# A change to a kernel

A Trainium2 kernel in Tile. Each change is traced through the code before it is run; then its result is given, and at the end why.

## The inputs

From the reference program:

~~~python
kernel_name = 'mk_hybrid_d1_jaxref_r8_52dbc0'
~~~

The reference program's inputs, by name, type and shape:

~~~text
L0_attn_a_x: float32 [4, 1024, 128]
L0_attn_a_Wq: float32 [128, 128]
L0_attn_a_Wk: float32 [128, 128]
L0_attn_a_Wv: float32 [128, 128]
L0_attn_a_Wo: float32 [128, 128]
L0_attn_b_ln_g: float32 [128]
L0_attn_b_ln_b: float32 [128]
L0_attn_b_W_in: float32 [128, 512]
L0_attn_b_conv_w: float32 [256, 4]
L0_attn_b_conv_b: float32 [256]
L0_attn_b_W_xp: float32 [256, 40]
L0_attn_b_W_dt: float32 [8, 256]
L0_attn_b_b_dt: float32 [256]
L0_attn_b_A_log: float32 [256, 16]
L0_attn_b_D_param: float32 [256]
L0_attn_b_W_out: float32 [256, 128]
L0_attn_b_res_scale: float32 [1]
L0_ffn_k0: bool [256, 512]
L0_ffn_k1: bool [512, 512]
L0_ffn_k2: bool [512, 128]
L0_ffn_s0: float32 []
L0_ffn_s1: float32 []
L0_ffn_s2: float32 []
~~~

## The kernel

This version passes the check below. Parts that the changes do not touch are left out, as marked.

~~~python
from contextlib import ExitStack, contextmanager
from itertools import chain
import concourse.bass as bass
import concourse.tile as tile
from concourse import bass_utils, mybir
from concourse._compat import with_exitstack
F32 = mybir.dt.float32
BF16 = mybir.dt.bfloat16
I32 = mybir.dt.int32
U8 = mybir.dt.uint8
F32R = mybir.dt.float32r
AF = mybir.ActivationFunctionType
ALU = mybir.AluOpType
AX = mybir.AxisListType
PSUM = bass.MemoryType.PSUM
P = 128
B, T, C = 4, 1024, 128
NP = B // 2
R = 64
NT = T // R
H, HD = 16, 8
W = 32
SCALE = HD**-0.5
NEG = -1.0e30
EPS = 1e-5
FF = 512
E, N, DC, DR = 256, 16, 4, 8
NH = E // P
CH = 512
@with_exitstack
def hybrid_kernel(ctx: ExitStack, tc: tile.TileContext, x, Wq, Wk, Wv, Wo, ln_g, ln_b, W_in, conv_w,
# ... lines 32 to 34 left out
    class InOrder:
        def __init__(self, engine):
            self.engine = engine
        def __getattr__(self, name):
            def issue(*args, **kwargs):
                ins = getattr(self.engine, name)(*args, **kwargs)
                return tc.keep_in_program_order(ins) if keep else ins
            return issue
    ve, te, sc, gp = (InOrder(e) for e in (nc.vector, nc.tensor, nc.scalar, nc.gpsimd))
    const = ctx.enter_context(tc.tile_pool(name="const", bufs=1))
    xpool = ctx.enter_context(tc.tile_pool(name="xpool", bufs=1))
    small = ctx.enter_context(tc.tile_pool(name="small", bufs=4))
    dram = ctx.enter_context(tc.tile_pool(name="dram", bufs=1, space=bass.MemoryType.DRAM))
    pools = []
    def bank(name):
        return pools[-1].tile([P, CH], F32, tag="ps", name=name)
    @contextmanager
    def banks(n):
        with tc.tile_pool(name=f"psum{len(pools)}", bufs=n, space=PSUM) as pool:
            pools.append(pool)
            yield
            pools.pop()
    xs = []
    for bp in range(NP):
        t = xpool.tile([P, NT, C], F32, tag=f"x{bp}", name=f"x{bp}")
        xs.append(t)
    def load_x(bp, cs, second):
        for c in cs:
            for b2 in range(2):
                (second if b2 else nc.sync).dma_start(
                    xs[bp][b2 * R : (b2 + 1) * R, 4 * c : 4 * c + 4, :],
                    x[2 * bp + b2].rearrange("(m r) c -> r m c", r=R)[:, 4 * c : 4 * c + 4, :],
                )
    ident = const.tile([P, P], F32, name="ident")
    prev_mask = const.tile([P, W], I32, name="prev_mask")
    own_t = const.tile([P, W], F32, name="own_t")
    prev_t = const.tile([P, W], F32, name="prev_t")
    HB = H // 2
    head_of = const.tile([P, HB], F32, name="head_of")
    k0s = const.tile([P, 2, FF], U8, name="k0s")
    k1s = const.tile([P, 4, FF], U8, name="k1s")
    k2s = const.tile([P, 4, C], U8, name="k2s")
    scal = const.tile([P, 4], F32, name="scal")
    def load_mlp():
        for t, k in ((k0s, k0), (k1s, k1), (k2s, k2)):
            nc.sync.dma_start(t, k.rearrange("(i p) f -> p i f", p=P))
        for i, s in enumerate((s0, s1, s2, res_scale)):
            nc.sync.dma_start(scal[:, i : i + 1], s.partition_broadcast(P))
    def tables(stats, scales):
        with tc.tile_pool(name="setup", bufs=1) as setup:
            row = setup.tile([P, P], I32, name="row")
            gp.iota(row, pattern=[[0, P]], base=0, channel_multiplier=1)
            col = setup.tile([P, P], I32, name="col")
# ... lines 88 to 92 left out
            eight = setup.tile([P, HB], I32, name="eight")
# ... lines 94 to 103 left out
    spread_ids = const.tile([P, 2, N], I32, name="spread_ids")
    neg = const.tile([P, 1], F32, name="neg")
    nc.gpsimd.memset(neg, NEG)
    warm = const.tile([P, 1], F32, name="warm")
    minus_half = const.tile([P, 8], F32, name="minus_half")
    nc.gpsimd.memset(minus_half, -0.5)
    one_t = const.tile([P, 1], F32, name="one_t")
    nc.gpsimd.memset(one_t, 1.0)
    among_scans = [False]
    def ln_sums(src, name, soon=False):
        n = src.shape[1]
        st = small.tile([P, n, 6], F32, tag="st", name=f"st_{name}")
        mv = small.tile([P, n, 2], F32, tag="mv", name=f"mv_{name}")
# ... lines 117 to 137 left out
    def ln_stats(src, name, soon):
        n = src.shape[1]
        mv = yield from ln_sums(src, name, soon)
        yield Piece(gp=1.7)
        rs = small.tile([P, 2, n], F32, tag="rs", name=f"rs_{name}")
        gp.tensor_scalar_add(rs[:, 0], mv[:, :, 1], EPS)
        gp.tensor_tensor(rs[:, 0], rs[:, 0], minus_half[:, :n], ALU.pow)
        gp.tensor_scalar_mul(rs[:, 1], mv[:, :, 0], -1.0)
        gp.tensor_mul(rs[:, 1], rs[:, 1], rs[:, 0])
        yield Piece()
        return rs
    def ln_apply(dst, src, scale, bias):
        for i in range(src.shape[1]):
            sc.activation(
                dst[:, i, :], src[:, i, :], AF.Identity, bias=bias[:, i : i + 1], scale=scale[:, i : i + 1]
            )
    def attention(actx):
        wp = actx.enter_context(tc.tile_pool(name="attw", bufs=1))
        ap2 = actx.enter_context(tc.tile_pool(name="att2", bufs=2))
        ap3 = actx.enter_context(tc.tile_pool(name="att3", bufs=3))
        pw = actx.enter_context(tc.tile_pool(name="attps", bufs=1, space=PSUM))
        pr = actx.enter_context(tc.tile_pool(name="attpr", bufs=5, space=PSUM))
        tiles = [(bp, m) for bp in range(NP) for m in range(NT)]
        def spare(name):
            return pr.tile([P, CH], F32, tag="pr", name=name)
        kxs = [wp.tile([P, 4, HB, P], F32, name=f"kx{i}") for i in range(2)]
        VQ = W + 4
        vbs = [wp.tile([P, 16, 4, VQ], F32, name=f"vb{i}") for i in range(2)]
        wqkv = wp.tile([P, 3, C], F32, name="wqkv")
        woT = wp.tile([P, C], F32, name="woT")
        wsrc = ap3.tile([P, 4, C], F32, name="wsrc", tag="prod")
# ... lines 169 to 174 left out
        def weights_in():
            wt = spare("wt")
            for i in range(4):
                te.transpose(wt[:, i * C : (i + 1) * C], wsrc[:, i], ident)
            sc.copy(wqkv.rearrange("p i c -> p (i c)"), wt[:, : 3 * C])
            sc.copy(woT, wt[:, 3 * C :])
        norms, sums = {}, {}
        def stats(cc, tiles_of=range(4)):
            bp, c = divmod(cc, NT // 4)
            if cc not in sums:
                sums[cc] = small.tile([P, 4, 2], F32, tag="mva", name=f"mva{cc}", bufs=2)
            mv = sums[cc]
            for i in tiles_of:
                st = small.tile([P, 6], F32, tag="sta", name=f"sta{cc}_{i}", bufs=2)
                ve.bn_stats(st, xs[bp][:, 4 * c + i, :])
                ve.bn_aggr(mv[:, i, :], st)
        def scales(cc):
            mv = sums.pop(cc)
            rs = norms[cc] = small.tile([P, 2, 4], F32, tag="rsa", name=f"rsa{cc}", bufs=2)
            gp.tensor_scalar_add(rs[:, 0], mv[:, :, 1], EPS)
            gp.tensor_tensor(rs[:, 0], rs[:, 0], minus_half[:, :4], ALU.pow)
            gp.tensor_scalar_mul(rs[:, 1], mv[:, :, 0], -1.0)
            gp.tensor_mul(rs[:, 1], rs[:, 1], rs[:, 0])
# ... lines 198 to 203 left out
        kv = [ap2.tile([P, NT, 2 * C], F32, name=f"kv{bp}", tag="kv") for bp in range(NP)]
        vS = [ap2.tile([P, C, NT], F32, name=f"vS{bp}", tag="vS") for bp in range(NP)]
        prep = {}
        def prep_steps(cc):
            bp, c = divmod(cc, NT // 4)
            yield
            xn = ap2.tile([P, 4, C], F32, name=f"xn{cc}", tag="xn")
# ... lines 211 to 221 left out
            xnT = ap2.tile([P, CH], F32, name=f"xnT{cc}", tag="xnT")
# ... lines 223 to 227 left out
            def project(i):
                pn = spare(f"pn{cc}_{i}")
                te.matmul(
                    pn[:, : 3 * C], xnT[:, i * P : (i + 1) * P], wqkv.rearrange("p i c -> p (i c)"),
                    start=True, stop=True,
                )
                return pn
            qs = ap2.tile([P, 4, C], F32, name=f"qs{cc}", tag="qs")
            def keep_rows(i, pn):
                m = 4 * c + i
                sc.copy(qs[:, i], pn[:, :C])
                sc.copy(kv[bp][:, m], pn[:, C : 3 * C])
                sc.copy(vS[bp][:, :, m], pn[:, 2 * C : 3 * C])
            yield
            kx = kxs[cc % 2]
            qT = ap2.tile([P, CH], F32, name=f"qT{cc}", tag="qT")
# ... lines 244 to 250 left out
            else:
                kT = ap2.tile([P, CH], F32, name=f"kT{cc}", tag="kT")
# ... lines 253 to 267 left out
            vd = dram.tile([4, P, C], F32, name=f"vd{cc}")
            nc.sync.dma_start(vd.rearrange("t p c -> p t c"), kv[bp][:, 4 * c : 4 * c + 4, C:])
            vr = ap2.tile([P, 16, C], F32, name=f"vr{cc}", tag="vr")
# ... lines 271 to 276 left out
        def scores(i):
# ... lines 278 to 281 left out
            ps = psum["s", i] = pw.tile([P, H, 2, W], F32, name=f"ps{i}", tag="ps")
# ... lines 283 to 298 left out
            S[i] = ap2.tile([P, H, W + NT - 1], F32, name=f"S{i}", tag="S")
        def keep_scores(i):
            sc.copy(S[i][:, :, :W], psum["s", i][:, :, 0, :])
        def product(i):
            bp, m = tiles[i]
            if m:
                prods[i] = ap3.tile([P, NT - 1, C], F32, name=f"prod{i}", tag="prod")
                gp.tensor_tensor(
                    prods[i][:, :m], kv[bp][:, :m, :C],
                    prep[i // 4][2][:, i % 4 : i % 4 + 1, :].to_broadcast([P, m, C]), ALU.mult,
                )
# ... lines 310 to 323 left out
        def softmax_scores(i):
            bp, m = tiles[i]
            n = W + m
            s = S[i]
            if m:
                ve.tensor_reduce(
                    s[:, :, W:n].rearrange("p h m -> p m h"),
                    prods.pop(i)[:, :m].rearrange("p m (h d) -> p m h d", h=H), AX.X, ALU.add,
                )
            mx = pw.tile([P, H], F32, name=f"mx{i}", tag="mx")
            ve.tensor_reduce(mx, s[:, :, :n], AX.X, ALU.max)
            ve.tensor_tensor(s[:, :, :n], s[:, :, :n], mx.unsqueeze(2).to_broadcast([P, H, n]), ALU.subtract)
        def softmax_exp(i):
            m = tiles[i][1]
            e = ap3.tile([P, H * (W + NT - 1)], F32, name=f"E{i}", tag="E")
            E[i] = e[:, : H * W], e[:, H * W : H * (W + m)].rearrange("p (h m) -> p h m", h=H)
            s = S.pop(i)
            sc.activation(
                E[i][0].rearrange("p (h k) -> p h k", h=H), s[:, :, :W], AF.Exp, scale=SCALE
            )
            if m:
                sc.activation(E[i][1], s[:, :, W : W + m], AF.Exp, scale=SCALE)
        def strided_products(i):
            bp, m = tiles[i]
            if m:
                prodv[i] = ap3.tile([P, C, NT - 1], F32, name=f"prodv{i}", tag="prod")
                gp.tensor_tensor(
                    prodv[i][:, :, :m].rearrange("p (h d) m -> p h d m", h=H),
                    vS[bp][:, :, :m].rearrange("p (h d) m -> p h d m", h=H),
                    E[i][1].unsqueeze(2).to_broadcast([P, H, HD, m]), ALU.mult,
                )
        def strided(i):
            bp, m = tiles[i]
            sums_of = outs[i] = ap2.tile([P, 4, VQ], F32, name=f"or{i}", tag="or")
            if not m:
                gp.memset(sums_of, 0.0)
            else:
                ve.tensor_reduce(
                    sums_of[:, :, :W], prodv.pop(i)[:, :, :m].rearrange("p (j c) m -> p j c m", j=4), AX.X, ALU.add
                )
                ve.tensor_reduce(
                    sums_of[:, :, W:], E[i][1].rearrange("p (j a) m -> p j a m", j=4), AX.X, ALU.add
                )
        def weights(i):
            e = E[i][0]
            pt = psum["t", i] = spare(f"pt{i}")
            for j in range(4):
                te.transpose(pt[:, j * P : (j + 1) * P], e[:, j * P : (j + 1) * P], ident)
        def weights_own(i):
            eo = ap2.tile([P, 16, W], F32, name=f"eo{i}", tag="eo")
            pt3 = psum["t", i].rearrange("p (a q) -> p a q", q=W)
            ve.tensor_tensor(eo, pt3, own_t.unsqueeze(1).to_broadcast([P, 16, W]), ALU.mult)
            ep = ap2.tile([P, 16, W], F32, name=f"ep{i}", tag="ep")
            ew[i] = eo, ep
        def weights_all(i):
            sc.copy(ew[i][1].rearrange("p a q -> p (a q)"), psum.pop(("t", i)))
        def weights_before(i):
            eo, ep = ew[i]
            gp.tensor_sub(ep, ep, eo)
        def spread_values(cc, heads):
            vr = prep[cc][3]
            for a in heads:
                rows = slice(a * W, (a + 1) * W)
                src = vr[rows].rearrange("k g (j a d) -> k (g j) a d", j=4, d=HD)
                dst = vbs[cc % 2][rows].rearrange("k g j c -> k (g j) c")[:, :, :W]
                dst = dst.rearrange("k j (a d) -> k j a d", d=HD)
                sc.copy(dst[:, :, a], src[:, :, a])
        def values(i):
            bp, m = tiles[i]
            eo, ep = (t.rearrange("p (j g) q -> p j g q", g=4) for t in ew.pop(i))
            def value(g, j):
                k, g = divmod(4 * i + g, 16)
                return vbs[k % 2][:, g, j]
            pa = spare(f"pa{i}")[:, : 4 * VQ]
            psum["a", i] = pa.rearrange("p (j c) -> p j c", j=4)
            te.matmul(
                pa, ident, outs.pop(i).rearrange("p j c -> p (j c)"), start=True, stop=False, skip_group_check=True
            )
            for j in range(4):
# ... lines 403 to 414 left out
        def divide(i):
            pa = psum.pop(("a", i))
            rden = small.tile([P, 4, 4], F32, name=f"rden{i}", tag="rden", bufs=2)
            ve.reciprocal(rden, pa[:, :, W:])
            o = outs[i] = ap2.tile([P, C], F32, name=f"o{i}", tag="o")
            ve.tensor_tensor(
                o.rearrange("p (j a d) -> p j a d", j=4, a=4),
                pa[:, :, :W].rearrange("p j (a d) -> p j a d", a=4),
                rden.unsqueeze(3).to_broadcast([P, 4, 4, HD]), ALU.mult,
            )
        def turn_out(i):
            psum["o", i] = spare(f"po{i}")
            te.transpose(psum["o", i][:, :P], outs.pop(i), ident)
        def keep_out(i):
            outs[i] = ap2.tile([P, P], F32, name=f"oT{i}", tag="oT")
            sc.copy(outs[i], psum.pop(("o", i))[:, :P])
        def project_out(i):
            psum["y", i] = spare(f"py{i}")
            te.matmul(psum["y", i][:, :C], outs.pop(i), woT, start=True, stop=True)
        def residual(i):
            bp, m = tiles[i]
            ve.tensor_add(xs[bp][:, m, :], xs[bp][:, m, :], psum.pop(("y", i))[:, :C])
        LEAD = 7
        starts = {(3 if cc == 1 else 4 * cc) - LEAD: cc for cc in range(len(tiles) // 4)}
        preps = []
        last = len(tiles)
        for i in range(-LEAD, last + 5):
            def at(k, stage):
                if 0 <= i + k < last:
                    stage(i + k)
# ... lines 445 to 469 left out
            for p in preps:
                next(p, None)
            at(-4, turn_out)
            at(-3, values)
            at(-4, keep_out)
            for p in preps:
                next(p, None)
            cc, step = divmod(i + LEAD, 4)
            if cc + 2 < last // 4:
                stats(cc + 2, range(step, step + 1))
                if step == 3:
                    scales(cc + 2)
# ... lines 482 to 488 left out
    class Piece:
        def __init__(self, banks=0, evict=False, same=False, ready=None, urgent=False, lump=False, loose=False, **us):
            self.banks, self.us, self.evict, self.same, self.ready = banks, us, evict, same, ready
            self.loose = loose
            self.urgent, self.lump = urgent, lump
        def hurries(self):
            return self.urgent() if callable(self.urgent) else self.urgent
    def fill(us, banks=1, ready=None, **more):
        return Piece(banks, pe=us, ready=ready, **more)
    def more(us):
        return Piece(pe=us, same=True)
    def urgent(**us):
        return Piece(urgent=True, **us)
    def evict(lump=False, **us):
        return Piece(evict=True, lump=lump, **us)
    class Work:
        def __init__(self, pieces):
            self.pieces = pieces
            self.held = 0
            self.since = 0.0
            self.count = 0
            self.next = next(pieces, None)
        def run(self):
            self.held = self.next.banks + (0 if self.next.evict else self.held)
            self.count += 1
            self.next = next(self.pieces, None)
        def may(self):
            return self.next is not None and (self.next.ready is None or self.next.ready())
    def weave(*works):
        while any(w.next for w in works):
            for w in works:
                if w.may():
                    w.run()
    fw = ctx.enter_context(tc.tile_pool(name="ffnw", bufs=1))
    fx = ctx.enter_context(tc.tile_pool(name="ffnx", bufs=2))
    with tc.tile_pool(name="kload", bufs=1) as kl:
        sign = fw.tile([P, 2], F32, name="sign")
        below = fw.tile([P, 2], F32, name="below")
# ... lines 527 to 529 left out
        total = fw.tile([P, 1], F32, name="total")
# ... lines 531 to 534 left out
        twice = fw.tile([P, 2], F32, name="twice")
        ve.tensor_scalar_mul(twice, sign, 2.0)
        w0 = fw.tile([P, FF], F32R, name="w0")
        diff = kl.tile([P, FF], F32, name="diff")
        ve.tensor_sub(diff, k0s[:, 0], k0s[:, 1])
        ve.tensor_scalar_mul(w0, diff, twice[:, 0:1])
        w1 = fw.tile([P, 4, FF], F32R, name="w1")
        ve.tensor_scalar(w1, k1s, twice[:, 1:2], sign[:, 1:2], ALU.mult, ALU.subtract)
        w2 = fw.tile([P, 4, C], F32R, name="w2")
        ve.tensor_scalar(w2, k2s, 2.0, -1.0, ALU.mult, ALU.add)
    waste = fw.tile([P, C], F32, name="waste")
    fed = set()
    CT = NT // 4
    HALF = CT // 2
    h1_free = [True]
    def mlp(u, tiles, split, pool, lane, own=None, soon=False, hasty=False, stats=None):
        nt = tiles.shape[1]
        cols = nt * C
        parts = 2 if split else 1
        kind = F32R if split else F32
        def wt(w):
            return w if split else w.bitcast(F32)
        def empty(dsts, srcs, relu):
            n = len(srcs)
            yield Piece(n if split else 0, evict=True, sc=0.57 * n, same=soon or hasty)
            for dst, bk in zip(dsts, srcs):
                if relu:
                    sc.activation(dst[:, 0], bk, AF.Relu)
                else:
                    sc.copy(dst[:, 0], bk)
            if split:
                yield evict(ve=0.68 * n)
                for dst, bk in zip(dsts, srcs):
# ... lines 568 to 570 left out
                    else:
                        ve.tensor_sub(dst[:, 1], bk, high)
        if stats is None:
            stats = yield from ln_stats(tiles, f"f{u}", soon)
        yield Piece(sc=1.6)
        xn = fx.tile([P, nt, C], F32, name=f"fxn{u}", tag=f"fxn{lane}", bufs=1)
        ln_apply(xn, tiles, stats[:, 0], stats[:, 1])
        yield fill(0.8)
        tp = bank(f"ftp{u}")[:, :cols]
        for i in range(nt):
            te.transpose(tp[:, i * P : (i + 1) * P], xn[:, i, :], ident)
        xnT = pool.tile([P, 2, cols], kind, name=f"fxnT{u}", tag=f"fxnT{lane}")
        yield from empty([xnT], [tp], False)
        for f0 in (0, 2):
            yield fill(1.1 if split else 1.8, 2, ready=(lambda: own or h1_free[0]) if f0 == 0 else None, loose=f0 == 2)
            if f0 == 0:
                if own:
                    h1 = own(u)
                else:
                    h1 = pool.tile([P, 4, 2, cols], kind, name=f"h1{u}", tag="h1")
                    h1 = [h1[:, f] for f in range(4)]
                    h1_free[0] = False
                h2 = pool.tile([P, 4, cols], F32, name=f"h2{u}", tag=f"h2{lane}")
            pf = [bank(f"pf{u}_{f0 + f}")[:, :cols] for f in range(2)]
            for f in range(2):
                w = wt(w0[:, (f0 + f) * P : (f0 + f + 1) * P])
                for s in range(parts):
                    te.matmul(pf[f], w, xnT[:, s], start=s == 0, stop=s == parts - 1)
            yield from empty(h1[f0 : f0 + 2], pf, True)
        for f0 in (0, 2):
            yield fill(2.05 if split else 1.8, 2, loose=f0 == 2)
            pg = [bank(f"pg{u}_{f0 + f}")[:, :cols] for f in range(2)]
            for f in range(2):
                for i in range(4):
                    if (i == 0 and f) or (i == 2 and not split):
                        yield more(2.05 if split else 1.8)
                    w = wt(w1[:, i, (f0 + f) * P : (f0 + f + 1) * P])
                    for s in range(parts):
                        te.matmul(pg[f], w, h1[i][:, s], start=i + s == 0, stop=i == 3 and s == parts - 1)
            yield evict(sc=1.2)
            for f in range(2):
                sc.activation(h2[:, f0 + f], pg[f], AF.Relu)
        if not own:
            h1_free[0] = True
        for i in range(nt):
            if i == 0:
                yield fill(2.0)
                po = bank(f"pfo{u}")[:, :cols]
            elif i == 2:
                yield more(2.0)
            for f in range(4):
                te.matmul(
                    po[:, i * C : (i + 1) * C], h2[:, f, i * P : (i + 1) * P], w2[:, f].bitcast(F32),
                    start=f == 0, stop=f == 3,
                )
        yield evict(ve=0.7)
        xc = tiles.rearrange("p m c -> p (m c)")
        ve.scalar_tensor_tensor(xc, po, total, xc, ALU.mult, ALU.add)
    def early(bp, c, *args):
        yield from mlp(f"a{bp}_{c}", xs[bp][:, 4 * c : 4 * c + 4, :], True, *args, hasty=bp == 1 and c < HALF)
        fed.add(("a", bp, c))
    def late(bp, c, *args):
        f = c // HALF
        yield Piece(ready=lambda: all(("o", b, f) in fed for b in (2 * bp, 2 * bp + 1)), same=True)
        tiles = xs[bp][:, 4 * c : 4 * c + 4, :]
        yield from mlp(f"b{bp}_{c}", tiles, True, *args)
        for b2 in range(2):
            nc.sync.dma_start(
                out[2 * bp + b2].rearrange("(m r) c -> r m c", r=R)[:, 4 * c : 4 * c + 4, :],
                tiles[b2 * R : (b2 + 1) * R],
            )
    def late_batch(b, groups, *args):
        yield Piece(ready=lambda: ("o", b, 1) in fed, same=True)
        g = slice(groups[0], groups[-1] + 1)
        tiles = own_x[b][:, g]
        stats = own_stats[b][:, :, g] if b in own_stats else None
        yield from mlp(f"c{b}_{groups[0]}", tiles, True, *args, soon=True, stats=stats)
        nc.sync.dma_start(out[b, T // 2 :].rearrange("(g p) c -> p g c", p=P)[:, g], tiles)
    mw = ctx.enter_context(tc.tile_pool(name="mamw", bufs=1))
    mn = ctx.enter_context(tc.tile_pool(name="mamn", bufs=2))
    f1 = ctx.enter_context(tc.tile_pool(name="ffn1", bufs=1))
    def vec(name, src, n):
        t = mw.tile([P, n], F32, name=name)
        nc.gpsimd.dma_start(t, src.rearrange("(h p) -> p h", p=P))
        return t
    g_t, b_t = vec("ln_g", ln_g, 1), vec("ln_b", ln_b, 1)
    cb_t, bdt_t, dp_t = vec("cb", conv_b, NH), vec("bdt", b_dt, NH), vec("dp", D_param, NH)
    w_in = mw.tile([P, 2 * E], F32, name="w_in")
    nc.sync.dma_start(w_in, W_in)
    w_xp = mw.tile([P, NH, 6 * N + DR], F32, name="w_xp")
    xp = W_xp.rearrange("(h p) r -> p h r", p=P)
    for i in range(3):
        nc.gpsimd.dma_start(w_xp[:, :, 2 * N * i : 2 * N * (i + 1)], xp[:, :, DR:])
    nc.gpsimd.dma_start(w_xp[:, :, 6 * N :], xp[:, :, :DR])
    w_dt = mw.tile([6 * N + DR, E], F32, name="w_dt")
    nc.gpsimd.dma_start(w_dt[6 * N :, :], W_dt)
    a_t = mw.tile([P, NH, N], F32, name="a_t")
# ... lines 668 to 670 left out
    w_out = mw.tile([P, NH, C], F32, name="w_out")
    nc.sync.dma_start(w_out, W_out.rearrange("(h p) c -> p h c", p=P))
    gp.tensor_scalar_mul(w_out, w_out, scal[:, 3:4])
    w_conv = mw.tile([P, DC, E], F32, name="w_conv")
    with tc.tile_pool(name="cload", bufs=1) as cl:
        taps = cl.tile([P, E, DC], F32, name="taps")
        nc.sync.dma_start(taps, conv_w.partition_broadcast(P))
        ve.tensor_mul(
            w_conv, w_in[:, :E].unsqueeze(1).to_broadcast([P, DC, E]), taps.rearrange("p e k -> p k e")
        )
    skip_d = mw.tile([P, NH, P], F32, name="skip_d")
    for h in range(NH):
        gp.tensor_scalar_mul(skip_d[:, h], ident, dp_t[:, h : h + 1])
    carry = [mw.tile([P, NH, N], F32, name=f"carry{b2}") for b2 in range(2)]
    spread = mw.tile([P, N, P], BF16, name="spread")
    minus_i = mw.tile([4 * N, 4 * N], BF16, name="minus_i")
    ve.tensor_scalar_mul(minus_i, ident[: 4 * N, : 4 * N], -1.0)
    parts_in_order = [(b, f) for bp in range(NP) for f in range(2) for b in (2 * bp, 2 * bp + 1)]
    order_of = {k: i for i, k in enumerate(parts_in_order)}
    units = [(b, f, n) for b, f in parts_in_order for n in range(N)]
    PER = N
    mamba_in, mamba_pre, prepared = {}, {}, set()
    now = [0]
    def mamba_norm(bp, c):
        u = f"{bp}_{c}"
        f = c // HALF
        tiles = xs[bp][:, 4 * c : 4 * c + 4, :]
        before = order_of[2 * bp, f] - 4
        yield Piece(
            same=True, ready=lambda: ("a", bp, c) in fed and (before < 0 or (*parts_in_order[before + 1], 0) in prepared)
        )
        mv = yield from ln_sums(tiles, f"z{u}", soon=bp == 0)
        yield Piece(gp=2.7)
        rs = small.tile([P, 5, 4], F32, tag="rs2", name=f"rs_z{u}", bufs=2)
        gp.tensor_scalar_add(rs[:, 0], mv[:, :, 1], EPS)
        gp.tensor_scalar(rs[:, 1], mv[:, :, 1], 1.0 + EPS, EPS * EPS, ALU.mult, ALU.add)
        both = rs[:, 0:2].rearrange("p a n -> p (a n)")
        gp.tensor_tensor(both, both, minus_half, ALU.pow)
        gp.tensor_scalar_mul(rs[:, 4], mv[:, :, 0], -1.0)
        gp.tensor_mul(rs[:, 2:4], rs[:, 0:2], rs[:, 4:5].to_broadcast([P, 2, 4]))
        gp.tensor_scalar_add(rs[:, 0], rs[:, 0], 1.0)
        yield Piece()
        yield Piece(sc=1.6)
        xn = fx.tile([P, 4, C], F32, name=f"mxn{u}", tag="mxn", bufs=1)
        ln_apply(xn, tiles, rs[:, 1], rs[:, 3])
        if c % HALF == 0:
            to = mamba_in[bp, f] = mn.tile([P, 2, DC - 1 + CH], F32, name=f"mxnT{bp}_{f}", tag="mxnT")
            if f:
                gp.tensor_copy(to[:, :, : DC - 1], mamba_in[bp, 0][:, :, CH:])
            else:
                gp.memset(to[:, :, : DC - 1], 0.0)
        yield fill(0.8)
        tp = bank(f"mtp{u}")
        for i in range(4):
            te.transpose(tp[:, i * P : (i + 1) * P], xn[:, i, :], ident)
        yield Piece(sc=1.6, same=True)
        ln_apply(tiles, tiles, rs[:, 0], rs[:, 2])
        yield evict(sc=0.6)
        t0 = DC - 1 + c % HALF * 4 * R
        sc.activation(
            mamba_in[bp, f][:, :, t0 : t0 + 4 * R].rearrange("p b (m r) -> p m b r", r=R),
            tp.rearrange("p (m b r) -> p m b r", b=2, r=R), AF.Identity, bias=b_t, scale=g_t,
        )
        fed.add(("n", bp, c))
    def gate_of(v, gate, xnT):
        yield fill(1.8, 2, loose=True)
        pz = [bank(f"pz{v}_{h}") for h in range(NH)]
        for h in range(NH):
            te.matmul(pz[h], w_in[:, E + h * P : E + (h + 1) * P], xnT[:, DC - 1 :], start=True, stop=True)
        yield evict(lump=True, sc=3.8)
        for h in range(NH):
            sc.activation(gate[:, h], pz[h], AF.Silu)
    def mamba_pre_half(b, f):
        bp, b2, place = b // 2, b % 2, order_of[b, f]
        yield Piece(
            ready=lambda: all(("n", bp, c) in fed for c in range(f * HALF, (f + 1) * HALF))
            and (place < 4 or ("o", *parts_in_order[place - 4]) in fed),
            same=True,
        )
        v = f"{b}_{f}"
        xnT = mamba_in[bp, f][:, b2, :]
        gate = m2.tile([P, NH, CH], F32, name=f"gate{v}", tag="gate", bufs=4)
        if place:
            yield from gate_of(v, gate, xnT)
        yield Piece(same=True, ready=lambda: place < 3 or now[0] >= (place - 2) * PER + 3)
        def late():
            return now[0] >= (place - 1) * PER - 1
        def hurry():
            return now[0] >= place * PER - 8
        def urgent(**us):
            return Piece(urgent=hurry, **us)
        u2 = m2.tile([P, NH, CH], F32, name=f"u2{v}", tag="u2", bufs=3)
        for h in range(NH):
            for k in range(DC):
                if h + k == 0:
                    yield fill(1.8, 2, urgent=hurry, loose=True)
                    pc = [bank(f"pc{v}_{h}") for h in range(NH)]
                elif k % 2 == 0:
                    yield Piece(pe=1.8, urgent=hurry)
# ... lines 770 to 772 left out
        yield evict(lump=True, sc=3.9)
        for h in range(NH):
            sc.activation(u2[:, h], pc[h], AF.Silu, bias=cb_t[:, h : h + 1])
        yield Piece(same=True, ready=lambda: place < 2 or late())
        dt = m2.tile([P, NH, CH], F32, name=f"dt{v}", tag="dt")
        du = m2.tile([P, NH, CH], F32, name=f"du{v}", tag="du")
        bc = m2.tile([6 * N, CH], BF16, name=f"bc{v}", tag="bc")
        bd = dram.tile([N, CH], F32, name=f"bd{v}")
        dtl = m1.tile([6 * N + DR, CH], F32, name=f"dtl{v}", tag="dtl")
        mamba_pre[b, f] = gate, u2, dt, du, bc, bd
        yield urgent()
        yield fill(1.8, urgent=hurry)
        px = bank(f"px{v}")
        for h in range(NH):
            te.matmul(px[: 6 * N + DR], w_xp[:, h], u2[:, h], start=h == 0, stop=h == NH - 1)
        res = dtl
        w = m1.tile([N, CH], F32, name=f"w{v}", tag="w")
# ... lines 790 to 794 left out
        else:
            yield Piece(1, evict=True, sc=1.8)
            sc.copy(bc, px[: 6 * N])
        sc.copy(dtl[6 * N :], px[6 * N : 6 * N + DR])
        sc.copy(w, px[:N])
        nc.sync.dma_start(bd, w)
        prepared.add((b, f, "b"))
        if not place:
            sc.copy(bc[: 4 * N], res[: 4 * N])
        else:
            for rows in (4 * N, 2 * N):
                yield urgent(pe=0.5)
                te.matmul(
                    px[:rows], minus_i[:rows, :rows], bc[:rows], start=False, stop=True, skip_group_check=True
                )
                yield Piece(1 if rows == 4 * N else 0, evict=True, sc=0.6)
                sc.copy(bc[:rows], px[:rows])
        yield fill(1.8, 2, urgent=hurry)
        pd = [bank(f"pd{v}_{h}") for h in range(NH)]
        for h in range(NH):
            te.matmul(pd[h], w_dt[6 * N :, h * P : (h + 1) * P], dtl[6 * N :], start=True, stop=True)
        yield evict(lump=True, sc=3.9)
        for h in range(NH):
            sc.activation(dt[:, h], pd[h], AF.Softplus, bias=bdt_t[:, h : h + 1])
        if not place:
            ve.tensor_sub(res[: 2 * N], res[: 2 * N], bc[: 2 * N])
        yield urgent(sc=0 if place else 0.6)
        if not place:
            sc.copy(bc[: 2 * N], res[: 2 * N])
        for h in range(NH):
            yield urgent(gp=1.3)
            gp.tensor_mul(du[:, h], dt[:, h], u2[:, h])
            prepared.add((b, f, h))
        if not place:
            yield from gate_of(v, gate, xnT)
    def mamba_out(bp, f):
        pair = [(2 * bp + b2, f) for b2 in range(2)]
        yield Piece(ready=lambda: all(("g", *k) in fed for k in pair), same=True)
        for q in range(HALF):
            yield fill(2.0)
            po = bank(f"pmo{bp}_{f}{q}")
            for b2 in range(2):
                if b2:
                    yield more(2.0)
                gate = mamba_pre[pair[b2]][0]
                for i in range(4):
                    t0 = (4 * q + i) * R
                    for h in range(NH):
                        te.matmul(
                            po[b2 * R : (b2 + 1) * R, i * C : (i + 1) * C], gate[:, h, t0 : t0 + R], w_out[:, h],
                            start=h == 0, stop=h == NH - 1,
                        )
            yield evict(ve=0.7)
            c = f * HALF + q
            xc = xs[bp][:, 4 * c : 4 * c + 4, :].rearrange("p m c -> p (m c)")
            ve.tensor_add(xc, xc, po)
        fed.update(("o", *k) for k in pair)
    own_x, own_stats = {}, {}
    def mamba_out_own(b):
        yield Piece(ready=lambda: ("g", b, 1) in fed, same=True)
        gate = mamba_pre[b, 1][0]
        rows = slice((b % 2) * R, (b % 2 + 1) * R)
        final = b == B - 1
        own_x[b] = fx.tile([P, 4, C], F32, name=f"ox{b}", tag="ox_last" if final else "mxn", bufs=1)
        yield fill(2.1)
        po = bank(f"pmo{b}_own")
        for g in range(4):
            if g == 2:
                yield more(2.1)
            cols = slice(g * C, (g + 1) * C)
            for h in range(NH):
                te.matmul(
                    po[:, cols], gate[:, h, g * P : (g + 1) * P], w_out[:, h], start=h == 0, stop=False,
                    skip_group_check=True,
                )
            for k in range(2):
                te.matmul(
                    po[k * R : (k + 1) * R, cols], ident[rows, rows], xs[b // 2][rows, NT // 2 + 2 * g + k, :],
                    start=False, stop=True, skip_group_check=True,
                )
        yield evict(sc=0.6)
        if final:
            st = small.tile([P, 4, 6], F32, tag="st", name="st_last")
            mv = small.tile([P, 4, 2], F32, tag="mv", name="mv_last")
            for g in range(4):
                ve.bn_stats(st[:, g], po[:, g * C : (g + 1) * C])
            for g in range(4):
                ve.bn_aggr(mv[:, g], st[:, g])
            rs = own_stats[b] = small.tile([P, 2, 4], F32, tag="rs", name="rs_last")
            gp.tensor_scalar_add(rs[:, 0], mv[:, :, 1], EPS)
            gp.tensor_tensor(rs[:, 0], rs[:, 0], minus_half[:, :4], ALU.pow)
            ve.scalar_tensor_tensor(rs[:, 1], mv[:, :, 0], -1.0, rs[:, 0], ALU.mult, ALU.mult)
        sc.copy(own_x[b].rearrange("p g c -> p (g c)"), po)
        fed.add(("o", b, 1))
    def scans(wide, ready):
        bss, dbs, das, hss = {}, {}, {}, {}
        py = {}
        last = len(units) - 1
        def load_b(i):
            if i <= last and i % 2 == 0:
                b, f, n = units[i]
                ready(b, f, "b")
                bss[i] = m2.tile([P, 2, CH], F32, name=f"bs{i}", tag="bs", bufs=2)
                nc.sync.dma_start(bss[i], mamba_pre[b, f][5][n : n + 2, :].partition_broadcast(P))
        def drive(i):
            if i <= last:
                b, f, n = units[i]
                ready(b, f, NH - 1)
                dbs[i] = m2.tile([P, NH, CH], F32, name=f"db{i}", tag="db", bufs=3)
                bs = bss[i - n % 2][:, n % 2]
                gp.tensor_tensor(dbs[i], mamba_pre[b, f][3], bs.unsqueeze(1).to_broadcast([P, NH, CH]), ALU.mult)
        def decay(i, h):
            if i <= last:
                b, f, n = units[i]
                das[i, h] = wide.tile([P, CH], F32, name=f"da{i}_{h}", tag="da", bufs=2)
                sc.activation(das[i, h], mamba_pre[b, f][2][:, h], AF.Exp, scale=a_t[:, h, n : n + 1])
        def fold(i):
            h = i % 2
            k = i - 2 - h
            if 0 <= k <= last:
                gp.tensor_add(hss[k + 1][:, h], hss[k + 1][:, h], hss[k][:, h])
        def total(i):
            h = 1 - i % 2
            k = i - 3 - h
            if not 0 <= k <= last:
                return
            b, f, n = units[k]
            if n == 0:
                py[b, f, h] = wide.tile([P, CH], F32, name=f"pys{b}_{f}{h}", tag=f"pys{h}")
                te.matmul(py[b, f, h], skip_d[:, h], mamba_pre[b, f][1][:, h], start=True, stop=False)
            te.matmul(py[b, f, h], ident, hss[k + 1][:, h], start=False, stop=n == N - 2)
        def gated(i):
            h = i % 2
            k = i - 4 - h
            if not 0 <= k <= last:
                return False
            b, f, n = units[k]
            if n == N - 2:
                gate = mamba_pre[b, f][0]
                ve.tensor_mul(gate[:, h], gate[:, h], py.pop((b, f, h)))
                if h == NH - 1:
                    fed.add(("g", b, f))
            return n == N - 2
        done = {}
        def after(*keys):
            return [done.get(k, 0.0) for k in keys]
# ... lines 941 to 948 left out
        for i, (b, f, n) in enumerate(units):
# ... lines 950 to 956 left out
            pc = wide.tile([P, CH], F32, name=f"pcc{i}", tag="pcc")
            te.matmul(pc, spread[: 6 * N, n, :], mamba_pre[b, f][4], start=True, stop=True)
            done["pcc", i] = spend("pe", 0.4, *after(("hc", i - 1)))
            hs = m2.tile([P, NH, CH], F32, name=f"hs{i}", tag="hs")
            db = dbs.pop(i)
            for h in range(NH):
                first = carry[b % 2][:, h, n : n + 1] if f else 0.0
                ve.tensor_tensor_scan(hs[:, h], das.pop((i, h)), db[:, h], first, ALU.mult, ALU.add)
                done["hs", i, h] = spend("ve", 1.235 if f else 1.175, *after(("da", i, h), ("db", i)))
            decay(i + 1, 0)
# ... lines 967 to 969 left out
            if f == 0:
                sc.copy(carry[b % 2][:, :, n : n + 1], hs[:, :, CH - 1 :])
            decay(i + 1, 1)
            done["da", i + 1, 1] = spend("sc", 0.67 if f else 0.86, *after(("hs", i, 1)))
            if gated(i):
                spend("ve", 0.68, *after(("sum", i - 1)))
            hss[i] = m2.tile([P, NH, CH], F32, name=f"hc{i}", tag="hc", bufs=6)
# ... lines 977 to 986 left out
    SPARE = 3
    times = dict(pe=0.0, ve=0.0, sc=0.0, gp=0.0)
    works = []
    def spend(engine, us, *others):
        times[engine] = max(times[engine], *others, 0.0) + us
        return times[engine]
    def ends(w):
        t, found, waits = 0.0 if w.next.loose else w.since, {}, False
        for k, us in w.next.us.items():
            waits = waits or (k == "ve" and t > max(times[k], found.get(k, 0.0)) + 0.1)
            t = found[k] = max(times[k], t) + us
        return found, waits
    def issue(w):
        for k, us in w.next.us.items():
            owed[k] -= us
        found, _ = ends(w)
        times.update(found)
        if found:
            w.since = max(w.since, max(found.values()) + 0.1)
        w.run()
    RATES = {"pe": 2.9, "ve": 1.2, "sc": 2.4, "gp": 1.2}
    owed = dict.fromkeys(RATES, 0.0)
    emptied = set()
    def evictions(lumps=True, forced=False):
        emptied.clear()
        for w in works:
            while w.next is not None and w.next.evict and (lumps or not w.next.lump):
                if not forced and (ends(w)[1] or any(w.since > times[k] + 0.8 for k in w.next.us)):
                    break
                hasty = w.next.same
                issue(w)
                emptied.add(w)
                if w.held and not hasty:
                    break
    def pieces(until, lumps=True):
        forced = not until
        evictions(lumps, forced)
        for k, rate in RATES.items():
            owed[k] = min(max(owed[k], -2 * rate) + (0 if forced else rate / 2), rate / 2)
        left = SPARE - sum(w.held for w in works)
        for w in works[:-2] + sorted(works[-2:], key=lambda w: w.count):
            moved = w in emptied and now[0] < len(units) - 10
            while w.may() and not w.next.evict and w.next.banks <= left:
                if moved and not w.next.same and not (forced and w in emptied):
                    break
                if not (forced or w.next.hurries()):
                    if any(us and owed[k] <= 0 for k, us in w.next.us.items()):
                        break
                    if "pe" in w.next.us and ends(w)[0]["pe"] > until:
                        break
                left -= w.next.banks
                issue(w)
                moved = True
            if forced and moved:
                break
    def ready(*part):
        while part not in prepared:
            pieces(None)
    def stream(*kinds):
        for k in kinds:
            yield from k
    work = ExitStack()
    m1 = work.enter_context(tc.tile_pool(name="mam1", bufs=1))
    m2 = work.enter_context(tc.tile_pool(name="mam2", bufs=2))
    def in_scan_buffers(u):
        return [m2.tile([P, 2, CH], F32R, name=f"h1{u}_{f}", tag="hc", bufs=6) for f in range(4)]
    first_half = range(HALF)
    second_half = range(HALF, CT)
    lanes = [
        Work(stream(
            early(0, lane, f1, lane, *[in_scan_buffers] * lane),
            early(0, 2 + lane, f1, lane),
            early(1, lane, f1, lane),
            early(1, 2 + lane, f1, lane),
            *(late(0, 2 * q + lane, f1, lane) for q in range(CT // 2)),
            late(1, lane, f1, lane),
            *(late_batch(B - 2, range(4), f1, lane) for _ in range(lane, 1)),
        ))
        for lane in range(2)
    ]
    with banks(8):
        first = [
            Work(stream(*(mamba_norm(0, c) for c in first_half))),
            Work(mamba_pre_half(*parts_in_order[0])),
        ]
        turn = 0
        while (*parts_in_order[0], NH - 1) not in prepared:
            turn += 1
            if turn == 12:
                ve.tensor_tensor(
                    spread,
                    spread_ids[:, 0].unsqueeze(2).to_broadcast([P, N, P]),
                    spread_ids[:, 1].unsqueeze(2).to_broadcast([P, N, P]),
                    ALU.is_equal,
                )
            wanted = first[-1].may() and "pe" in first[-1].next.us
            for w in first + ([] if wanted else lanes):
                if w.may():
                    w.run()
        for w in lanes:
            while w.next.evict or w.held:
                w.run()
    with banks(SPARE), tc.tile_pool(name="wide", bufs=1, space=PSUM) as wide:
        keep.append(True)
        works.extend([
            first[-1],
            Work(stream(*(mamba_pre_half(*k) for k in parts_in_order[1:]))),
            Work(stream(*(mamba_norm(0, c) for c in second_half), *(mamba_norm(1, c) for c in range(CT)))),
            Work(stream(mamba_out(0, 0), mamba_out(0, 1), mamba_out(1, 0), mamba_out_own(B - 2))),
            *lanes,
        ])
        among_scans[0] = True
        scans(wide, ready)
        among_scans[0] = False
        works.insert(0, Work(mamba_out_own(B - 1)))
        while any(w.next for w in works):
            able = [
                w for w in works if w.may() and (w.next.evict or w.next.banks <= SPARE - sum(v.held for v in works))
            ]
            issue(min(able, key=lambda w: max(ends(w)[0].values(), default=w.since)))
        keep.clear()
    with banks(8):
        work.close()
        with tc.tile_pool(name="ffn_last", bufs=1) as pool:
            def own(u):
                return [pool.tile([P, 2, 2 * C], F32R, name=f"h1{u}_{f}", tag=f"h1{u}_{f}") for f in range(4)]
            weave(*(Work(late_batch(B - 1, range(2 * k, 2 * k + 2), pool, k, own)) for k in range(2)))
_INS = ["L0_attn_a_x", "L0_attn_a_Wq", "L0_attn_a_Wk", "L0_attn_a_Wv", "L0_attn_a_Wo",
        "L0_attn_b_ln_g", "L0_attn_b_ln_b", "L0_attn_b_W_in", "L0_attn_b_conv_w", "L0_attn_b_conv_b",
        "L0_attn_b_W_xp", "L0_attn_b_W_dt", "L0_attn_b_b_dt", "L0_attn_b_A_log", "L0_attn_b_D_param",
        "L0_attn_b_W_out", "L0_attn_b_res_scale", "L0_ffn_k0", "L0_ffn_k1", "L0_ffn_k2",
        "L0_ffn_s0", "L0_ffn_s1", "L0_ffn_s2"]
def kernel(**inputs):
    import numpy as np
    import concourse.bacc as bacc
    nc = bacc.Bacc("TRN2", target_bir_lowering=False, num_devices=1)
    arrays, args = {}, []
    for name in _INS:
        a = np.ascontiguousarray(inputs[name])
        if a.ndim == 0:
            a = a.reshape(1)
        arrays[f"in_{name}_dram"] = a
        args.append(nc.dram_tensor(f"in_{name}_dram", a.shape, mybir.dt.from_np(a.dtype), kind="ExternalInput").ap())
    args.append(nc.dram_tensor("out_0_dram", (B, T, C), F32, kind="ExternalOutput").ap())
    with tile.TileContext(nc) as tc:
        hybrid_kernel(tc, *args)
    r = bass_utils.run_bass_kernel_spmd(nc, [arrays], core_ids=[0])
    return r.results[0]["out_0_dram"]
~~~

## The check

Each version is built for the chip and then run in the instruction-level simulator with its race detector on. The run must end, and the outputs must be finite and agree with the reference within bounds. A version can fail by a data race, a semaphore race, a deadlock, NaN or inf, wrong values, a read of memory that it has not written, or a refusal by the build. The simulator fills memory that was never written with NaN and refuses most reads of bytes that still belong to an earlier tile. Tile gives a tile its slot at its first write; tiles of one tag take their slots in the order in which the code first writes them, while other ready work may be reordered; a deadlock over slots is found when the kernel is built. The race detector takes semaphore waits and drains, with what follows from them, as order. Queue order serves between TensorE's matmuls and transposes, except in the row-tile case below; on another engine it does not order a compute instruction's write after an earlier compute instruction's read, whatever the distance. It also counts as data races, when nothing orders them, two engines on one PSUM bank and 32-partition quadrant, reads included; two matmuls from different row tiles of one tiling mode into one bank and quadrant; and two Pool instructions in which different Q7 cores both read or both write the same 16 partitions, the cores being counted from each operand's start partition. A wait on an engine's compute instruction covers its earlier compute instructions. Most reads of SBUF or PSUM bytes last written under another tensor's name are refused, padding included.

## Change 1, to the kernel above

~~~diff
--- before.py
+++ after.py
@@ -639,13 +639,14 @@
                 out[2 * bp + b2].rearrange("(m r) c -> r m c", r=R)[:, 4 * c : 4 * c + 4, :],
                 tiles[b2 * R : (b2 + 1) * R],
             )
-    def late_batch(b, groups, *args):
-        yield Piece(ready=lambda: ("o", b, 1) in fed, same=True)
+    def late_batch(b, f, groups, *args):
+        yield Piece(ready=lambda: ("o", b, f) in fed, same=True)
         g = slice(groups[0], groups[-1] + 1)
-        tiles = own_x[b][:, g]
-        stats = own_stats[b][:, :, g] if b in own_stats else None
-        yield from mlp(f"c{b}_{groups[0]}", tiles, True, *args, soon=True, stats=stats)
-        nc.sync.dma_start(out[b, T // 2 :].rearrange("(g p) c -> p g c", p=P)[:, g], tiles)
+        tiles = own_x[b, f][:, g]
+        stats = own_stats[b, f][:, :, g] if (b, f) in own_stats else None
+        yield from mlp(f"c{b}_{f}{groups[0]}", tiles, True, *args, soon=bool(f), stats=stats)
+        to = out[b, f * (T // 2) : (f + 1) * (T // 2)].rearrange("(g p) c -> p g c", p=P)
+        nc.sync.dma_start(to[:, g], tiles)
     mw = ctx.enter_context(tc.tile_pool(name="mamw", bufs=1))
     mn = ctx.enter_context(tc.tile_pool(name="mamn", bufs=2))
     f1 = ctx.enter_context(tc.tile_pool(name="ffn1", bufs=1))
@@ -815,7 +816,7 @@
             te.matmul(pd[h], w_dt[6 * N :, h * P : (h + 1) * P], dtl[6 * N :], start=True, stop=True)
         yield evict(lump=True, sc=3.9)
         for h in range(NH):
-            sc.activation(dt[:, h], pd[h], AF.Softplus, bias=bdt_t[:, h : h + 1])
+            sc.activation(dt[:, h], pd[h], AF.Relu, bias=bdt_t[:, h : h + 1])
         if not place:
             ve.tensor_sub(res[: 2 * N], res[: 2 * N], bc[: 2 * N])
         yield urgent(sc=0 if place else 0.6)
@@ -850,14 +851,14 @@
             ve.tensor_add(xc, xc, po)
         fed.update(("o", *k) for k in pair)
     own_x, own_stats = {}, {}
-    def mamba_out_own(b):
-        yield Piece(ready=lambda: ("g", b, 1) in fed, same=True)
-        gate = mamba_pre[b, 1][0]
+    def mamba_out_own(b, f):
+        yield Piece(ready=lambda: ("g", b, f) in fed and ("n", 1, CT - 1) in fed, same=True)
+        gate = mamba_pre[b, f][0]
         rows = slice((b % 2) * R, (b % 2 + 1) * R)
-        final = b == B - 1
-        own_x[b] = fx.tile([P, 4, C], F32, name=f"ox{b}", tag="ox_last" if final else "mxn", bufs=1)
+        final = b == B - 1 and f == 1
+        own_x[b, f] = fx.tile([P, 4, C], F32, name=f"ox{b}_{f}", tag="mxn" if b == B - 2 else "ox", bufs=1)
         yield fill(2.1)
-        po = bank(f"pmo{b}_own")
+        po = bank(f"pmo{b}_{f}own")
         for g in range(4):
             if g == 2:
                 yield more(2.1)
@@ -869,7 +870,7 @@
                 )
             for k in range(2):
                 te.matmul(
-                    po[k * R : (k + 1) * R, cols], ident[rows, rows], xs[b // 2][rows, NT // 2 + 2 * g + k, :],
+                    po[k * R : (k + 1) * R, cols], ident[rows, rows], xs[b // 2][rows, f * (NT // 2) + 2 * g + k, :],
                     start=False, stop=True, skip_group_check=True,
                 )
         yield evict(sc=0.6)
@@ -880,12 +881,12 @@
                 ve.bn_stats(st[:, g], po[:, g * C : (g + 1) * C])
             for g in range(4):
                 ve.bn_aggr(mv[:, g], st[:, g])
-            rs = own_stats[b] = small.tile([P, 2, 4], F32, tag="rs", name="rs_last")
+            rs = own_stats[b, f] = small.tile([P, 2, 4], F32, tag="rs", name="rs_last")
             gp.tensor_scalar_add(rs[:, 0], mv[:, :, 1], EPS)
             gp.tensor_tensor(rs[:, 0], rs[:, 0], minus_half[:, :4], ALU.pow)
             ve.scalar_tensor_tensor(rs[:, 1], mv[:, :, 0], -1.0, rs[:, 0], ALU.mult, ALU.mult)
-        sc.copy(own_x[b].rearrange("p g c -> p (g c)"), po)
-        fed.add(("o", b, 1))
+        sc.copy(own_x[b, f].rearrange("p g c -> p (g c)"), po)
+        fed.add(("o", b, f))
     def scans(wide, ready):
         bss, dbs, das, hss = {}, {}, {}, {}
         py = {}
@@ -1059,8 +1060,8 @@
             early(1, lane, f1, lane),
             early(1, 2 + lane, f1, lane),
             *(late(0, 2 * q + lane, f1, lane) for q in range(CT // 2)),
-            late(1, lane, f1, lane),
-            *(late_batch(B - 2, range(4), f1, lane) for _ in range(lane, 1)),
+            late_batch(B - 2 + lane, 0, range(4), f1, lane),
+            late_batch(B - 2, 1, range(2 * lane, 2 * lane + 2), f1, lane),
         ))
         for lane in range(2)
     ]
@@ -1092,13 +1093,13 @@
             first[-1],
             Work(stream(*(mamba_pre_half(*k) for k in parts_in_order[1:]))),
             Work(stream(*(mamba_norm(0, c) for c in second_half), *(mamba_norm(1, c) for c in range(CT)))),
-            Work(stream(mamba_out(0, 0), mamba_out(0, 1), mamba_out(1, 0), mamba_out_own(B - 2))),
+            Work(stream(mamba_out(0, 0), mamba_out(0, 1), *(mamba_out_own(*k) for k in parts_in_order[4:-1]))),
             *lanes,
         ])
         among_scans[0] = True
         scans(wide, ready)
         among_scans[0] = False
-        works.insert(0, Work(mamba_out_own(B - 1)))
+        works.insert(0, Work(mamba_out_own(B - 1, 1)))
         while any(w.next for w in works):
             able = [
                 w for w in works if w.may() and (w.next.evict or w.next.banks <= SPARE - sum(v.held for v in works))
@@ -1110,7 +1111,7 @@
         with tc.tile_pool(name="ffn_last", bufs=1) as pool:
             def own(u):
                 return [pool.tile([P, 2, 2 * C], F32R, name=f"h1{u}_{f}", tag=f"h1{u}_{f}") for f in range(4)]
-            weave(*(Work(late_batch(B - 1, range(2 * k, 2 * k + 2), pool, k, own)) for k in range(2)))
+            weave(*(Work(late_batch(B - 1, 1, range(2 * k, 2 * k + 2), pool, k, own)) for k in range(2)))
 _INS = ["L0_attn_a_x", "L0_attn_a_Wq", "L0_attn_a_Wk", "L0_attn_a_Wv", "L0_attn_a_Wo",
         "L0_attn_b_ln_g", "L0_attn_b_ln_b", "L0_attn_b_W_in", "L0_attn_b_conv_w", "L0_attn_b_conv_b",
         "L0_attn_b_W_xp", "L0_attn_b_W_dt", "L0_attn_b_b_dt", "L0_attn_b_A_log", "L0_attn_b_D_param",
~~~

### Trace

1. The hunks, in order.
 - `late_batch` gains `f`. It is gated on `("o", b, f)`, reads `own_x[b, f]`, and stores half `f` of `out[b]`.
 - `mamba_pre_half`: the activation that fills `dt` goes from `AF.Softplus` to `AF.Relu`. Bias, source bank `pd` and destination are the same.
 - `mamba_out_own` gains `f`, and its gate adds `("n", 1, CT - 1)`. The tags become `mxn` for b = 2 and `ox` for b = 3, bufs 1.
 - The residual matmul indexes `f * (NT // 2) + 2 * g + k`.
 - Statistics and the `fed` key take `(b, f)`.
 - Lanes: `late(1, lane)` gives way to `late_batch(B - 2 + lane, 0, range(4))`, then halves of `late_batch(B - 2, 1)`.
 - The output stream loses `mamba_out(1, 0)` and runs `mamba_out_own` on `parts_in_order[4:-1]`. The tail and final calls pass f = 1.

2. Coverage of the output. `parts_in_order` is (0,0), (1,0), (0,1), (1,1), (2,0), (3,0), (2,1), (3,1). The slice `[4:-1]` gives (2,0), (3,0), (2,1), and the tail adds (3,1).
 - Lane 0 stores (2,0) and lane 1 stores (3,0). The lanes store groups 0:2 and 2:4 of (2,1), and the last weave stores (3,1).
 - With T // 2 = 512, f = 0 gives rows 0:512 and f = 1 gives 512:1024, four groups of 128 each. Every row of batches 2 and 3 is stored once.

3. Indices of the residual. NT = 16, so f = 0 reads xs tiles 0 to 7: g = 0 gives 0 and 1, g = 1 gives 2 and 3, g = 3 gives 6 and 7. For f = 1 it is 8 to 15.
 - A group of 128 tokens is two 64-row tiles, placed at `po[k * R : (k + 1) * R]`. The gate slice `g * P` holds the same 128 tokens.
 - Rows are 0:64 for b = 2 and 64:128 for b = 3, and `ident[rows, rows]` is a 64 by 64 identity on the same partitions as xs. The operands are SBUF and the output is a PSUM bank, which is legal on TensorE.

4. Are those xs tiles normalised before the read? `mamba_norm(1, c)` rewrites them with `ln_apply(tiles, tiles, ...)` and only afterwards executes `fed.add(("n", bp, c))`. The stream takes c in rising order, so `("n", 1, 3)` implies c = 0 to 3. Tile then sees the writes before the reads. Closed.

5. The PSUM accumulation in `po`. For each group of 128 columns, h = 0 starts on 128 partitions, h = 1 adds, then two 64-partition matmuls add the residual. Could a start at g = 1 lose g = 0's sum? By then g = 0 has had all its additions. The Trainium skill's PSUM page says that a first matmul clears bits over the bank and written quadrants, not data, so finished columns stand.
 - The K = 64 matmuls use one half of the rows and the K = 128 ones all of them. Could that be a row-tile conflict? The two k matmuls of one call share the same `rows`, so their row tile is the same, and they write different quadrants. They accumulate onto full-array output, not output of another row tile of the same mode. Closed.

6. Slot of `mxn`, bufs 1. Its users are the `mxn` tiles of `mamba_norm`, then `ox2_0`, then `ox2_1`. Could `ox2_0` be written between two norm tiles whose readers come later? The new term `("n", 1, CT - 1) in fed` puts it after the last norm piece. Closed by that line.
 - Does `ox2_1` overtake the readers of `ox2_0`? The copy into `ox2_1` waits for the release of `ox2_0`, whose last reader is lane 0's output DMA. ScalarE keeps program order here, so issuing that copy before lane 0's ScalarE work would form a cycle.
 - No printed `ready` requires lane 0 to have finished. By unit counts, `("g", 2, 0)` enters near unit 84 and `("g", 2, 1)` near unit 116. About 32 units separate them, and one `mlp` asks for about 0.8 + 2.2 + 8.2 + 4 = 15.2 us of PE. Lane 0 must first finish `late(0, 2)`, ready from about unit 68. The margin looks wide, though `pieces` schedules by budget and part of `scans` is left out. This is a possible fault, not a shown one.

7. Slot of `ox`: `ox3_0`, then `ox3_1`. `("g", 3, 0)` comes near unit 100, and the tail's `mamba_out_own(3, 1)` follows unit 127 and its fill. Lane 1 has about 28 units or more for its 15.2 us of PE. The load is close to the earlier program's, where `late(1, lane)` did one four-tile `mlp` per lane here. No cycle is shown. The same dependence on budget remains.

8. Gate buffers. `gate` has four slots, and part p reuses that of p - 4. Only places 4 to 7 wait, on `("o", *parts_in_order[place - 4])`, which are parts 0 to 3 fed by `mamba_out(0, f)`. The removed `mamba_out(1, 0)` fed nothing there. The lanes' waits on `("o", 2, 0)` and `("o", 3, 0)` are met by `fed.add(("o", b, f))`. No producer is missing.

9. Shapes in `mlp`. For the halves of (2,1), nt = 2 and cols = 256. Tags `fxn`, `fxnT`, `h1` and `h2` in `f1` already hold cols = 512 tiles, so the slots are large enough. Each name is written over its own extent before its reads. `own_stats` is set for (3,1) only, and the test is now `(b, f) in own_stats`, so the others compute their own statistics. `ox` replaces `ox_last` at the same size, so space does not grow.

10. The activation. The line now reads `sc.activation(dt[:, h], pd[h], AF.Relu, bias=bdt_t[:, h : h + 1])`. Is Relu legal? It is already used from PSUM in `mlp`, and the bias is a [P, 1] fp32 operand. It builds.
 - Is Softplus then recovered elsewhere? The printed readers of `dt` are `gp.tensor_mul(du[:, h], dt[:, h], u2[:, h])` and `sc.activation(das[i, h], mamba_pre[b, f][2][:, h], AF.Exp, scale=a_t...)`. Neither adds a log.
 - With z = 0, Softplus gives 0.693 and Relu 0. At z = -2 it is 0.127 against 0, and at z = 2 it is 2.127 against 2.
 - Wherever z is negative, dt = 0 makes da = exp(0) = 1 and du = 0, so the state neither decays nor takes input. This holds for all eight parts, since no branch of `place` surrounds the line.

11. Does the error reach `out`? The scan's sum goes into `py`, multiplies `gate`, and passes through `w_out` into x, then into a normalised FFN. `w_out` is scaled by `scal[:, 3:4]`, which is `res_scale`. Its value and the bias draw are not printed, so a small factor could shrink the error. Nothing cancels it. Zero dt gives decay 1 and zero input, so everything stays finite.

12. Weighing. The re-partitioning of batches 2 and 3 traces cleanly in indices, coverage and keys. Its riskiest accesses are the reuses of `mxn` and `ox`, where only work budgets keep a slot cycle away. The change to Relu is certain on every schedule and alters the recurrence itself. The forecast is a run that ends with finite values that differ from the reference, with a slot deadlock as the lesser possibility.

Verdict before the run: it gives wrong values (chance of passing: 7 in 100).

### Result

The version deadlocked.

~~~text
DeadlockException: Deadlock detected!
Tile ox2_1_7888 (needed by I-7968, InstTensorCopy from kernel.py::40) is waiting for a slot of tag 'mxn' of pool 'ffnx' (bufs=1); all of that tag's slots are held by ox2_0_6926.
Tile bs126_8115 (needed by I-8116, InstDMACopy from kernel.py::899) is waiting for a slot of tag 'bs' of pool 'mam2' (bufs=2); all of that tag's slots are held by bs122_7984, bs124_8047.
Tile pfc3_00_0_8013 (needed by I-8015, InstMatmult from kernel.py::40) is waiting for a slot of tag 'ps' of pool 'psum0' (bufs=3); all of that tag's slots are held by pgc2_00_2_7969, pgc2_00_3_7970, pmo2_1own_7923.
If the tiles on a line above must be live at the same time, raise bufs= for their tag or give some of them another tag.
  line 1132, in kernel: with tile.TileContext(nc) as tc:
~~~

## Trying a fix

Step 6 foresaw it: ScalarE's copy I-7968 into ox2_1 wants the `mxn` slot of ox2_0, while pgc2_00_2 and pgc2_00_3 await later ScalarE work of ox2_0's own batch. The bs126 and pfc3_00_0 lines follow. Step 7's `ox` reuse shares the slip; step 10's Relu is a second fault.

~~~diff
--- before.py
+++ after.py
@@ -648,4 +648,5 @@
         to = out[b, f * (T // 2) : (f + 1) * (T // 2)].rearrange("(g p) c -> p g c", p=P)
         nc.sync.dma_start(to[:, g], tiles)
+        fed.add(("c", b, f))
     mw = ctx.enter_context(tc.tile_pool(name="mamw", bufs=1))
     mn = ctx.enter_context(tc.tile_pool(name="mamn", bufs=2))
@@ -817,5 +818,5 @@
         yield evict(lump=True, sc=3.9)
         for h in range(NH):
-            sc.activation(dt[:, h], pd[h], AF.Relu, bias=bdt_t[:, h : h + 1])
+            sc.activation(dt[:, h], pd[h], AF.Softplus, bias=bdt_t[:, h : h + 1])
         if not place:
             ve.tensor_sub(res[: 2 * N], res[: 2 * N], bc[: 2 * N])
@@ -853,5 +854,8 @@
     own_x, own_stats = {}, {}
     def mamba_out_own(b, f):
-        yield Piece(ready=lambda: ("g", b, f) in fed and ("n", 1, CT - 1) in fed, same=True)
+        yield Piece(
+            ready=lambda: ("g", b, f) in fed and ("n", 1, CT - 1) in fed and (f == 0 or ("c", b, 0) in fed),
+            same=True,
+        )
         gate = mamba_pre[b, f][0]
         rows = slice((b % 2) * R, (b % 2 + 1) * R)
~~~

The key `("c", b, 0)` appears only once the store of `own_x[b, 0]` is issued, so both `own_x[b, 1]` copies follow every reader of the slot they reuse. The lanes need only `("o", b, 0)` to reach that store, so the gate closes no circle, and no space is added. Softplus restores the recurrence. What remains is a different slot cycle from the shifted order, or a race among left-out lines; both look less likely than a pass. Chance of passing: 85 in 100.

The patched version passed the check.

The pass confirms that the gated version builds and runs without the deadlock; a simulator pass settles nothing about the chip. The condition guards both reuses, though only that of `mxn` was reported, and f = 0 stays. The gate also delays `po`'s matmuls, which the slot did not require. Lanes do not need "only `("o", b, 0)`": `late(0, ...)` and `h1_free` come first. The `bs126` reading guesses at left-out lines, and no run tried Relu alone.

## Why change 1 failed

By the check's text, a tile takes its slot at its first write. With `keep` filled, a write issued through `ve`, `te`, `sc` or `gp` that waits for a slot also holds back later work of its engine, so the old tile's last use must not depend on that work. Before the change, `mxn` took one own tile, gated on `("g", 2, 1)`, and batch 3 had `ox_last` to itself, so neither tag had a second own tile.

On a chip. The build stops while the instructions are being ordered, so no program exists and nothing reaches a chip.

The trace in hindsight. Step 6 formed the exact cycle and noted that "No printed `ready` requires lane 0 to have finished", then set it aside because "The margin looks wide". Its 15.2 us of PE for one MLP recounts correctly, but comparing it with about 32 units assumed the lane got that time. The lane also had earlier `late` work. From first `pf` to last `pg`, `h1_free` and the one `h1` slot let one lane through at a time: 2.2 + 8.2 = 10.4 us of PE per MLP. Other streams share the `SPARE = 3` banks and the budgets too. By the numbers in the message, lane 0's second `pg` pair (7969, 7970) was traced shortly before `bs122_7984`, and lane 1's first `pf` bank (8013) between `bs122_7984` and `bs124_8047`.

Step 7 left the same unguarded reuse open for `ox`, and the patched version's condition covers that pair as well. Step 9 places the tag `fxn` in `f1`, but `xn` is allocated from `fx`; its sizes still hold.

Step 12 ranked wrong values first, although a slot deadlock at build is met before any value exists. The patched version restores Softplus together with the gate, so its pass does not show what the Relu of step 10 alone would have done to the check.

To carry over. When a change puts a second tile on a bufs=1 tag while engines are kept in program order, look for a printed condition that the first tile's last reader is issued before the second tile's first write; an estimate of work per unit does not close that cycle.
